# A change to a kernel

A Trainium2 kernel in raw Bass. Each change is traced through the code before it is run; then its result is given, and at the end why.

## The inputs

From the reference program:

~~~python
kernel_name = 'mk_xattn_seq_d4_seqx_r8_eb9bf3'
~~~

The reference program's inputs, by name, type and shape:

~~~text
x: float32 [8, 100, 256]
ctx_1024: float32 [8, 1444, 128]
pos_1xS: int32 [1, 100]
mask_BxS2_bk0: bool [8, 1444]
mask_BxS_ik0: int32 [8, 100]
L0_xattn_ln_q_g: float32 [256]
L0_xattn_ln_q_b: float32 [256]
L0_xattn_Wq: float32 [256, 1024]
L0_xattn_Wkv: float32 [128, 2048]
L0_xattn_Wo: float32 [1024, 256]
L0_xattn_attn_gate: float32 [1]
L0_xattn_ln_ff_g: float32 [256]
L0_xattn_ln_ff_b: float32 [256]
L0_xattn_W1: float32 [256, 1024]
L0_xattn_W2: float32 [1024, 256]
L0_xattn_ff_gate: float32 [1]
L1_xattn_ln_in_w: float32 [256]
L1_xattn_ln_post_attn_w: float32 [256]
L1_xattn_ln_post_cross_w: float32 [256]
L1_xattn_v_qkv: float32 [256, 768]
L1_xattn_l_qkv: float32 [256, 768]
L1_xattn_v_dense: float32 [256, 256]
L1_xattn_l_dense: float32 [256, 256]
L1_xattn_cq_w: float32 [256, 128]
L1_xattn_ckv_w: float32 [128, 256]
L1_xattn_cdense_w: float32 [128, 256]
L1_xattn_v_gate: float32 [256, 688]
L1_xattn_v_up: float32 [256, 688]
L1_xattn_v_down: float32 [688, 256]
L1_xattn_l_gate: float32 [256, 688]
L1_xattn_l_up: float32 [256, 688]
L1_xattn_l_down: float32 [688, 256]
L2_xattn_W_mem: float32 [256, 128]
L2_xattn_W_gate: float32 [256, 512]
L2_xattn_b_gate: float32 [256]
L2_xattn_norm_w: float32 [256]
L3_xattn_W_mem: float32 [256, 128]
L3_xattn_W_gate: float32 [256, 512]
L3_xattn_b_gate: float32 [256]
L3_xattn_norm_w: float32 [256]
~~~

## The kernel

This version passes the check below. Parts that the changes do not touch are left out, as marked.

~~~python
import numpy as np
import concourse.bass as bass
from concourse import mybir
from contextlib import ExitStack
FP32 = mybir.dt.float32
FP32R = mybir.dt.float32r
U8 = mybir.dt.uint8
I32 = mybir.dt.int32
ALU = mybir.AluOpType
ACT = mybir.ActivationFunctionType
AX = mybir.AxisListType
P = 128
B, S, D = 8, 100, 256
T = B * S
HALF = T // 2
C = D // P
# ... lines 17 to 20 left out
HD1, CHD1 = 16, 8
# ... lines 22 to 45 left out
LEAD = 1024
# ... lines 47 to 61 left out
def build_layers(nc, ins, out):
    ctx = ExitStack()
    with ctx:
# ... lines 65 to 71 left out
        work = sb("work", [P, 9160])
# ... lines 73 to 88 left out
        vm = sb("vm", [P, T])
# ... lines 90 to 96 left out
        ps = ctx.enter_context(nc.psum_tensor("ps", [P, 8, 512], FP32))
        mask_u8 = late[:, :].bitcast(U8)
        rot = late[:, 0:P]
        causal = late[0:S, P:P + S]
        rstat = late[0:S, P + S:P + S + 6 * HEADS].rearrange("p (j n) -> p j n", j=2)
        raw = work[:, 0:1536]
        outT = work[:, 1536:3136]
        bias = work[:, 3136:6024].rearrange("p (j k) -> p j k", j=2)
        rbc = work[:, 6024:7048].rearrange("p (j k) -> p j k", j=2)
        diag = work[:, 7048:7560].rearrange("p (j k) -> p j k", j=4)
        qb = work[:, 7560:9160].rearrange("p (j k) -> p j k", j=2)
        raw_narrow = wide[:, 5:7, :].rearrange("p u k -> p (u k)")[:, 0:1536]
        xe = work[:, 1536:4736].rearrange("p (e c t) -> p e c t", e=2, c=C)
# ... lines 110 to 115 stand in the diff
        wo = wflat[:, 0:2048].rearrange("p (c n) -> p c n", c=8)
        w1 = wflat[:, 2048:4096].rearrange("p (c n) -> p c n", c=C)
        w2 = wflat[:, 4096:6144].rearrange("p (c n) -> p c n", c=8)
        wqkv = wflat[:, 6144:9216].rearrange("p (e c n) -> p e c n", e=2, c=C)
        wcq = wflat[:, 9216:9472].rearrange("p (c n) -> p c n", c=C)
        wdn1 = wflat[:, 0:1024].rearrange("p (e c n) -> p e c n", e=2, c=C)
        kbd = wflat[:, 1024:4224].rearrange("p (j h q) -> p j h q", j=2, h=HEADS)
        sself = wflat[0:S, 4224:7424].rearrange("p (j h q) -> p j h q", j=2, h=HEADS)
        wgu = wflat[:, 0:5504].rearrange("p (g e c n) -> p g e c n", g=2, e=2, c=C)
# ... lines 125 to 137 left out
        qk = big[:, 0:4 * T].rearrange("p (c t) -> p c t", c=4)
# ... lines 139 to 144 left out
        hexp = big[:, 0:12 * HALF].rearrange("p (e c t) -> p e c t", e=2, c=FC1)
        mc = big[:, 0:2 * T].rearrange("p (c t) -> p c t", c=C)
        gate = big[:, 2 * T:4 * T].rearrange("p (c t) -> p c t", c=C)
        ctxT = xn
        rotated = work[:, 4736:5536].rearrange("p (j t) -> p j t", j=2)
# ... lines 150 to 156 left out
        VEC = {n: k for k, n in enumerate(
            ["ln_q_g", "ln_q_b", "ln_ff_g", "ln_ff_b", "ln_in", "ln_cross", "ln_post", "n2", "n3", "b2", "b3"])}
        def raw_ctx(l):
            return raw if len(ATTS[l]["groups"]) > 1 else raw_narrow
        def vcol(name, c):
            return vec[:, 2 * VEC[name] + c:2 * VEC[name] + c + 1]
# ... lines 163 to 172 left out
        load_rot = sem("load_rot")
# ... lines 174 to 184 left out
        norm_ok = sem("norm_ok")
        gates_ok = sem("gates_ok")
        DENSE = ["q0", "o0", "f1", "f2", "qk", "rt", "vt", "d1", "cq", "cd", "gu", "dn", "g2", "g3"]
        mm = {n: sem(f"{n}_mm") for n in DENSE}
        ev = {n: sem(f"{n}_ev") for n in DENSE}
        rt_s = sem("rt_s")
        xe_v = sem("xe_v")
        xe_l = sem("xe_l")
# ... lines 193 to 202 left out
        rope = sem("rope")
        sa_kbd = sem("sa_kbd")
        sa_s = sem("sa_s")
        sa_m = sem("sa_m")
# ... lines 207 to 215 left out
        sa_out = sem("sa_out")
        wcv_ok = sem("wcv_ok")
        stored = sem("stored")
        base = [{n: LEAD + B * sum(COUNTS[m][n] for m in range(l)) for n in A} for l in range(5)]
# ... lines 220 to 224 left out
        def wait(eng, l, name, i, j, k=0):
# ... lines 226 to 232 left out
        def plan(a, k, nxt, after_next=False):
# ... lines 234 to 244 left out
            return [(m * a["item_slots"] // n, it) for m, it in enumerate(items)]
# ... lines 246 to 261 left out
        def _(sp):
            for n in STARTED_BY["sync"]:
                sp.sem_inc(A[n], LEAD)
            sp.dma_start(x[:, :, :], ins["xT"]).then_inc(load_x, 16)
            for dst, src in [(vec[:, :], ins["vec"]), (ident[:, :], ins["ident"]),
# ... lines 267 to 270 left out
                sp.dma_start(dst, src).then_inc(load_consts, 16)
# ... lines 272 to 274 left out
            def attention_loads(l, ready):
                narrow = len(ATTS[l]["groups"]) == 1
                def load_ctxT(i, j):
                    wait(sp, l, "t_lo" if narrow else "n_lo", i, j - 1, 1)
                    carry_wait(sp, "loads")
                    sp.dma_start(raw[:, 0:SK], ins["ctxT"][bass.ds(sp.snap(i * 2 + j), 1), :, :]
                                 .rearrange("o p k -> p (o k)")).then_inc(A["raw_t"], 16)
                def load_queries(i, j):
                    b = sp.snap(i * 2 + j)
                    ready()
# ... lines 285 to 337 left out
            attention_loads(0, lambda: sp.wait_ge(ev["q0"], 16))
# ... lines 339 to 346 left out
            sp.dma_start(rot, ins["rot"]).then_inc(load_rot, 16)
            sp.dma_start(causal, ins["causal"]).then_inc(load_rot, 16)
# ... lines 349 to 354 left out
            attention_loads(1, lambda: sp.wait_ge(ev["cq"], 2))
# ... lines 356 to 361 left out
                sp.dma_start(wdown[:, e, 0:FC1 - 1, :], ins["down"][e, 0:(FC1 - 1) * P, :]
                             .rearrange("(c p) n -> p c n", p=P)).then_inc(load_down, 16)
                sp.dma_start(wdown[0:FF1 % P, e, FC1 - 1, :], ins["down"][e, (FC1 - 1) * P:FF1, :])\
                  .then_inc(load_down, 16)
            for l in (2, 3):
                if l == 2:
                    sp.wait_ge(mm["cd"], 4)
                else:
                    sp.wait_ge(mm["g2"], 4)
# ... lines 371 to 378 stand in the diff
        def _(pe):
            for n in STARTED_BY["tensor"]:
                pe.sem_inc(A[n], LEAD)
            pe.sem_inc(sa_ctt, LEAD)
            pe.sem_inc(sa_s, LEAD)
            pe.sem_inc(sa_c, LEAD)
            def bank(t, m):
                return ps[:, 4 * t + m % 4, 0:HALF]
            def half(ap, t):
                return ap[:, t * HALF:(t + 1) * HALF]
            def norm(n, centre):
                if centre:
                    for t in range(2):
                        if n == 0:
                            pe.wait_ge(load_x, 16)
                            pe.wait_ge(consts, 1)
                        else:
                            pe.wait_ge(ev["o0"], 2 * t + 2)
                        for c in range(C):
                            last = pe.matmul(bank(t, 0), ones[:, :], half(x[:, c, :], t), start=c == 0, stop=c == C - 1)
                        last.then_inc(mean_mm, 1)
                for t in range(2):
                    pe.wait_ge(squared, 2 * n + t + 1)
                    for c in range(C):
                        last = pe.matmul(bank(t, 1), ones[:, :], half(xn[:, c, :], t), start=c == 0, stop=c == C - 1)
                    last.then_inc(var_mm, 1)
            def dense(name, tiles, operands, ready):
                for t in range(2):
                    ready(t)
                    for m in range(tiles):
                        if m >= 4:
                            pe.wait_ge(ev[name], t * tiles + m - 3)
                        ops = operands(t, m)
                        rows = ops[0][0].shape[1]
                        for n, (w, v) in enumerate(ops):
                            last = pe.matmul(bank(t, m)[0:rows, :], w, v, start=n == 0, stop=n == len(ops) - 1)
                        last.then_inc(mm[name], 1)
            def attention(l):
# ... lines 417 to 420 left out
                def q_piece(i, j, xq):
# ... lines 422 to 431 left out
                    dst = ps[:, xq % 3, :]
                    if l == 0:
                        h0, h1 = a["q_pieces"][xq]
                        for n in range(h0, h1):
                            h = head_at(n)
                            r = DH0 * (h % 2)
                            last = pe.matmul(dst[:, (n - h0) * S:(n - h0 + 1) * S], wk0[r:r + DH0, h // 2, :],
                                             qb[r:r + DH0, p, (h // 2) * S:(h // 2 + 1) * S], start=True, stop=True)
                    elif l == 1:
                        last = pe.matmul(dst[:, 0:c1 - c0], wck, qbd1[:, c0:c1], start=True, stop=True)
                    else:
                        for c in range(C):
                            last = pe.matmul(dst[:, 0:S], wmem[:, c, :], qb[:, p, c * S:(c + 1) * S],
                                             start=c == 0, stop=c == C - 1)
                    last.then_inc(A["q_mm"], 1)
                def s_piece(i, j, g, u, jj):
# ... lines 448 to 463 left out
                    dst = ps[0:m, jj, 0:k1 - k0]
                    for r, (w, v) in enumerate([(qhi, thi), (qhi, tlo), (qlo, thi)]):
                        last = pe.matmul(dst, w[:, p, col:col + m], v[:, p, k0:k1], start=r == 0, stop=r == 2)
                    last.then_inc(A["s_mm"], 1)
                def t_tile(i, j, k, c):
# ... lines 469 to 472 left out
                    dst = ps[:, 3 + tt % ring, :]
                    off = 0
                    for ch in tiles[c]:
                        kr, ks = chunk_rows(ch), chunk_start(ch)
                        for u, rows in enumerate(groups[k]):
                            src = wide[0:rows, slot_of(a, k, u, j), ks:ks + kr]
                            last = pe.transpose(dst[0:kr, off:off + rows], src, ident[0:rows, 0:rows])
                            off += rows
                    last.then_inc(A["t_mm"], 1)
                def pv_tile(i, j, k, c):
# ... lines 483 to 489 left out
                    for n, ch in enumerate(tiles[c]):
                        kr = chunk_rows(ch)
                        for r, (lh, rh) in enumerate([(nhi, pthi), (nhi, ptlo), (nlo, pthi)]):
# ... lines 493 to 496 left out
                def rb(i, j, k):
# ... lines 498 to 503 left out
                    for u, rows in enumerate(groups[k]):
# ... lines 505 to 534 left out
                def step(i, j, k, nxt, before=None, after_next=False):
                    last = k == ngr - 1
                    items = plan(a, k, nxt, after_next)
                    for s in range(nt + 2):
# ... lines 539 to 545 left out
                        if before is not None and s - a["c_slot"] in range(a["c_pieces"]):
# ... lines 547 to 580 left out
            norm(0, True)
            def ready(t):
                pe.wait_ge(norm_ok, 2 * t + 2)
                if t == 0:
                    pe.wait_ge(load_w0, 48)
                    pe.wait_ge(cossin_ok, 1)
            dense("q0", 8, lambda t, m: [(wq[:, c, m * P:(m + 1) * P], half(xn[:, c, :], t)) for c in range(C)], ready)
            pe.wait_ge(ev["q0"], 16)
            attention(0)
            def ready(t):
                pe.wait_ge(A["c_ev"], done(0, "c_ev"))
                pe.wait_ge(load_wo, 16)
            dense("o0", 2, lambda t, m: [(wo[:, c, m * P:(m + 1) * P], half(big8[:, c, :], t)) for c in range(8)], ready)
            norm(1, True)
            def ready(t):
                pe.wait_ge(norm_ok, 4 + 2 * t + 2)
                pe.wait_ge(load_w12, 32)
            dense("f1", 8, lambda t, m: [(w1[:, c, m * P:(m + 1) * P], half(xn[:, c, :], t)) for c in range(C)], ready)
            def ready(t):
                pe.wait_ge(ev["f1"], 8 * t + 8)
            dense("f2", 2, lambda t, m: [(w2[:, c, m * P:(m + 1) * P], half(big8[:, c, :], t)) for c in range(8)], ready)
            norm(2, False)
            def experts(w, t, m, n=P):
                return [(w[:, e, c, m * P:m * P + n], half(xe[:, e, c, :], t)) for e in range(2) for c in range(C)]
            def ready(t):
# ... lines 606 to 623 stand in the diff
                    pe.wait_ge(sa_m, i * 8 + (LEAD + 4 * (j - 1) + n + 1))
                    last = pe.matmul(ps[0:S, n, 0:4 * S], qsb[:, j % 2, n // 2, :], kbd[:, j % 2, 4 * n:4 * n + 4, :],
                                     start=True, stop=True)
                    last.then_inc(sa_s, 1)
            def sa_transposes(i, j):
                pe.wait_ge(sa_e, i * 2 + (LEAD + j + 1))
                for n in range(4):
                    pe.wait_ge(sa_pt, i * 8 + (LEAD + 4 * j + n - 1))
                    for h in range(4):
# ... lines 633 to 635 left out
            def sa_values(i, j):
                pe.wait_ge(sa_pt, i * 8 + (LEAD + 4 * j + 4))
                pe.wait_ge(sa_ct, i * 2 + (LEAD + j))
                for h in range(HEADS):
                    last = pe.matmul(ps[0:S, 6, h * HD1:(h + 1) * HD1], ptself[:, h, :],
                                     vtok[:, bass.ds(i * 2 + j, 1), h * HD1:(h + 1) * HD1].rearrange("p o d -> p (o d)"),
                                     start=True, stop=True)
                last.then_inc(sa_c, 1)
            def sa_turn(i, j):
                pe.wait_ge(sa_ct, i * 2 + (LEAD + j + 1))
                pe.wait_ge(sa_out, i * 2 + (LEAD + j))
# ... lines 647 to 652 stand in the diff
            sa_values(0, 0)
            with pe.Fori(0, B // 2 - 1) as i:
                for j in (1, 2):
                    sa_scores(i, j + 1)
                    sa_transposes(i, j)
                    sa_turn(i, j - 1)
                    sa_values(i, j)
            sa_transposes(B // 2 - 1, 1)
            sa_turn(B // 2 - 1, 0)
            sa_values(B // 2 - 1, 1)
            sa_turn(B // 2 - 1, 1)
            def ready(t):
                pe.wait_ge(xe_l, 2 + t + 1)
                pe.wait_ge(load_d1, 32)
# ... lines 667 to 673 stand in the diff
            pe.wait_ge(load_w1att, 32)
            attention(1)
            def ready(t):
                pe.wait_ge(A["c_ev"], done(1, "c_ev"))
                pe.wait_ge(load_cd, 16)
            dense("cd", 2, lambda t, m: [(wcd[:, m * P:(m + 1) * P], half(cT, t))], ready)
            norm(4, False)
            for t in range(2):
                if t == 0:
                    pe.wait_ge(load_gu, 64)
                pe.wait_ge(xe_l, 4 + t + 1)
                for m in range(FC1):
# ... lines 686 to 688 left out
                    for g in range(2):
                        for n in range(4):
                            e, c = n // 2, n % 2
                            last = pe.matmul(ps[0:rows, 4 * t + (2 * m + g) % 4, 0:HALF],
                                             wgu[:, g, e, c, m * P:m * P + rows], half(xe[:, e, c, :], t),
# ... lines 694 to 697 left out
                pe.wait_ge(ev["gu"], t * FC1 + FC1)
                for m in range(C):
                    for n in range(2 * FC1):
                        e, c = n // FC1, n % FC1
                        rows = min(P, FF1 - c * P)
                        last = pe.matmul(bank(t, m), wdown[0:rows, e, c, m * P:(m + 1) * P], hexp[0:rows, e, c, :],
                                         start=n == 0, stop=n == 2 * FC1 - 1)
                    last.then_inc(mm["dn"], 1)
            for l in (2, 3):
                name = f"g{l}"
                pe.wait_ge(load_w23, 48 * (l - 1))
# ... lines 709 to 715 stand in the diff
                dense(name, 2, lambda t, m: [(wgate[:, n, m * P:(m + 1) * P], half((x if n < 2 else mc)[:, n % 2, :], t))
                                             for n in range(4)], ready)
                norm(l + 3, False)
        @block.scalar
        def _(act):
            for n in STARTED_BY["scalar"]:
                act.sem_inc(A[n], LEAD)
            act.sem_inc(sa_e, LEAD)
            act.sem_inc(sa_pt, LEAD)
            act.sem_inc(sa_out, LEAD)
            def bank(t, m):
                return ps[:, 4 * t + m % 4, 0:HALF]
            def tok(ap, t):
                return ap[:, :, t * HALF:(t + 1) * HALF]
            def norm(n, centre, eps):
                for t in range(2):
                    if centre:
                        act.wait_ge(centred, 2 * n + t + 1)
                        src = xc
                    else:
                        x_ready(n, t)
                        src = x
                    act.activation(tok(xn, t), tok(src, t), ACT.Square).then_inc(squared, 1)
                for t in range(2):
                    act.wait_ge(var_mm, 2 * n + t + 1)
                    act.activation(rstd[:, t * HALF:(t + 1) * HALF], bank(t, 1), ACT.Sqrt, bias=eps[:, 0:1],
                                   scale=1.0 / D)\
                       .then_inc(std_ok, 1)
            def x_ready(n, t):
                if n == 2:
                    act.wait_ge(ev["f2"], 2 * t + 2)
                elif n == 3:
                    act.wait_ge(ev["d1"], 2 * t + 2)
                elif n == 4:
                    act.wait_ge(ev["cd"], 2 * t + 2)
                else:
                    act.wait_ge(fuse, 4 * (n - 5) + 2 * t + 2)
            def attention(l):
# ... lines 754 to 756 left out
                scale = 1.0 if l < 2 else D ** -0.5
                def q_hi(i, j, xq):
                    wait(act, l, "q_mm", i, j, xq + 1)
                    c0, c1 = q_cols(a, xq)
                    act.activation(qhi[:, j % 2, c0:c1], ps[:, xq % 3, 0:c1 - c0], ACT.Copy, scale=scale)\
                       .then_inc(A["q_hi"], 1)
                def p_exp(i, j, g, u):
# ... lines 764 to 766 left out
                    act.activation(wide[0:m, s, :], wide[0:m, s, :], ACT.Exp, bias=negmax[0:m, s:s + 1], scale=-1.0,
                                   accum_out=den[0:m, s:s + 1]).then_inc(A["p_exp"], 1)
                def pt_hi(i, j, k, c):
# ... lines 770 to 774 left out
                    act.activation(pthi[0:kr, tt % ring, 0:w], ps[0:kr, 3 + tt % ring, 0:w], ACT.Copy)\
                       .then_inc(A["pt_hi"], 1)
                def rb_out(i, j, k):
# ... lines 778 to 781 left out
                    act.activation(rbc[:, g_par, 0:w], ps[:, 7, 0:w], ACT.Copy).then_inc(A["rb_sb"], 1)
                def c_out(i, j, xq):
                    b = i * 2 + j
                    wait(act, l, "c_mm", i, j, xq + 1)
                    if l == 0:
                        dst, w = big8[:, 4 * xq:4 * xq + 4, bass.ds(b * S, S)], 4
                    elif l == 1:
                        dst, w = cT[:, bass.ds(b * S, S)].unsqueeze(1), 1
                    else:
                        dst, w = mc[:, :, bass.ds(b * S, S)], 2
                    act.activation(dst, ps[:, 7, 0:w * S].rearrange("p (c t) -> p c t", c=w), ACT.Copy)\
                       .then_inc(A["c_ev"], 1)
                def step(i, j, k, nxt, before=None, after_next=False):
# ... lines 795 to 797 left out
                    for s in range(nt + 2):
# ... lines 799 to 806 left out
                        if before is not None and s - a["c_slot"] in range(a["c_pieces"]):
# ... lines 808 to 839 left out
            norm(0, True, eps5)
            act.wait_ge(consts, 2)
            for t in range(2):
                for m in range(8):
                    act.wait_ge(mm["q0"], 8 * t + m + 1)
                    act.activation(big8[:, m, t * HALF:(t + 1) * HALF], bank(t, m), ACT.Copy, scale=DH0 ** -0.5)\
                       .then_inc(ev["q0"], 1)
            attention(0)
            norm(1, True, eps5)
            for t in range(2):
                for m in range(8):
                    act.wait_ge(mm["f1"], 8 * t + m + 1)
                    act.activation(big8[:, m, t * HALF:(t + 1) * HALF], bank(t, m), ACT.Gelu).then_inc(ev["f1"], 1)
            norm(2, False, eps6)
# ... lines 854 to 860 stand in the diff
            def sa_exp(i, j):
                act.wait_ge(sa_sub, i * 2 + (LEAD + j + 1))
                act.activation(sself[:, j % 2, :, :], sself[:, j % 2, :, :], ACT.Exp).then_inc(sa_e, 1)
            def sa_copies(i, j):
                for n in range(4):
                    act.wait_ge(sa_t, i * 8 + (4 * j + n + 1))
                    if n == 0:
                        act.wait_ge(sa_c, i * 2 + (LEAD + j))
                    act.activation(ptself[:, 4 * n:4 * n + 4, :], ps[0:S, 4 + n % 2, 0:4 * S]
                                   .rearrange("p (h q) -> p h q", h=4), ACT.Copy).then_inc(sa_pt, 1)
            def sa_result(i, j):
                act.wait_ge(sa_ctt, i * 2 + (LEAD + j + 1))
                act.activation(ctxT[:, :, bass.ds((i * 2 + j) * S, S)],
                               ps[:, 7, 0:2 * S].rearrange("p (c t) -> p c t", c=C), ACT.Copy).then_inc(sa_out, 1)
# ... lines 875 to 885 left out
            norm(3, False, eps6)
            for t in range(2):
                act.wait_ge(mm["cq"], t + 1)
                act.activation(cq[:, t * HALF:(t + 1) * HALF], bank(t, 0), ACT.Copy, scale=float(np.float32(CHD1 ** -0.5)))\
                   .then_inc(ev["cq"], 1)
            attention(1)
            norm(4, False, eps6)
            for t in range(2):
                for m in range(FC1):
# ... lines 895 to 898 left out
                    act.activation(gsilu[0:rows, m % 2, :], ps[0:rows, 4 * t + (2 * m) % 4, 0:HALF], ACT.Silu)\
                       .then_inc(gu_silu, 1)
            for l in (2, 3):
                attention(l)
                name = f"g{l}"
                for t in range(2):
                    for m in range(C):
                        act.wait_ge(mm[name], 2 * t + m + 1)
                        act.activation(gate[:, m, t * HALF:(t + 1) * HALF], bank(t, m), ACT.Sigmoid,
                                       bias=vcol(f"b{l}", m)).then_inc(ev[name], 1)
                norm(l + 3, False, eps6)
        @block.vector
        def _(dve):
            for n in STARTED_BY["vector"]:
                dve.sem_inc(A[n], LEAD)
            for s_ in (sa_m, sa_x, sa_sub, sa_den, sa_ct):
                dve.sem_inc(s_, LEAD)
            steps = [0]
            def chain(ins):
                steps[0] += 1
                ins.then_inc(norm_step, 1)
                dve.wait_ge(norm_step, steps[0])
            def bank(t, m):
                return ps[:, 4 * t + m % 4, 0:HALF]
            def tok(ap, t):
# ... lines 924 to 930 stand in the diff
                        dve.scalar_tensor_tensor(tok(xc, t), both(bank(t, 0)), -1.0 / D, tok(x, t), ALU.mult, ALU.add)\
                           .then_inc(centred, 1)
                src = xc if centre else x
                for t in range(2):
# ... lines 935 to 947 stand in the diff
                        dve.wait_ge(mm[name], 2 * t + m + 1)
                        xs = x[:, m, t * HALF:(t + 1) * HALF]
                        if gcol is None:
                            dve.tensor_tensor(xs, bank(t, m), xs, ALU.add).then_inc(ev[name], 1)
# ... lines 952 to 962 stand in the diff
                nu = sum(len(g) for g in groups)
                nt, ngr = len(tiles), len(groups)
                scale = 1.0 if l < 2 else D ** -0.5
                def t_hi(i, j):
                    wait(dve, l, "s_mm", i, j - 1, 0)
                    wait(dve, l, "raw_t", i, j, 16)
                    dve.tensor_copy(thi[:, j % 2, :], raw[:, 0:SK]).then_inc(A["t_hi"], 1)
                def n_hi(i, j):
# ... lines 971 to 973 left out
                def t_lo(i, j):
                    wait(dve, l, "t_hi", i, j, 1)
                    dve.tensor_tensor(tlo[:, j % 2, :], raw[:, 0:SK], thi[:, j % 2, :].bitcast(FP32), ALU.subtract)\
                       .then_inc(A["t_lo"], 1)
                def make_bias(i, j):
                    if l == 0:
                        wait(dve, l, "raw_m", i, j, 16)
                        dve.tensor_scalar(bias[:, j % 2, :], mask_u8, BIG, -BIG, ALU.mult, ALU.add)\
                           .then_inc(A["bias"], 1)
                def q_lo(i, j, xq):
                    c0, c1 = q_cols(a, xq)
                    wait(dve, l, "q_hi", i, j, xq + 1)
                    dve.scalar_tensor_tensor(qlo[:, j % 2, c0:c1], ps[:, xq % 3, 0:c1 - c0], scale,
                                             qhi[:, j % 2, c0:c1].bitcast(FP32), ALU.mult, ALU.subtract)\
                       .then_inc(A["q_lo"], 1)
                def s_neg(i, j, g, u, jj):
# ... lines 990 to 1001 left out
                    dve.tensor_tensor_reduce(out=wide[0:m, s, k0:k1], in0=ps[0:m, jj, 0:k1 - k0],
                                             in1=bias[0:m, j % 2 if l == 0 else 0, k0:k1], scale=-1.0, scalar=FMAX,
                                             op0=ALU.add, op1=ALU.min, accum_out=negmin3[0:m, s, jj:jj + 1])\
# ... lines 1005 to 1015 left out
                def pt_lo(i, j, k, c):
# ... lines 1017 to 1020 left out
                    dve.tensor_tensor(ptlo[0:kr, tt % ring, 0:w], ps[0:kr, 3 + tt % ring, 0:w],
                                      pthi[0:kr, tt % ring, 0:w].bitcast(FP32), ALU.subtract).then_inc(A["pt_lo"], 1)
                def o_ev(i, j, k):
# ... lines 1024 to 1030 left out
                    dve.tensor_tensor(outT[:, c0:c0 + w], ps[:, 6, 0:w], rbc[:, g_par, 0:w], ALU.mult)\
# ... lines 1032 to 1089 left out
                            step(i, j, k, True, True)
                for j in range(2):
                    for k in range(ngr):
                        step(B // 2 - 1, j, k, j == 0)
            dve.wait_ge(cossin_mm, 1)
            dve.tensor_copy(cossin[:, :, :], ps[:, 7, 0:2 * S].rearrange("p (n s) -> p n s", n=2)).then_inc(cossin_ok, 1)
            norm(0, True, "ln_q_g", "ln_q_b")
            attention(0)
            dve.wait_ge(gates_ok, 1)
# ... lines 1099 to 1106 stand in the diff
                    q4 = qk[:, m, t * HALF:(t + 1) * HALF].rearrange("p (b s) -> p b s", s=S)
                    r4 = rotated[:, n % 2, :].rearrange("p (b s) -> p b s", s=S)
                    cos4 = cossin[:, 0, :].unsqueeze(1).to_broadcast([P, 4, S])
                    sin4 = cossin[:, 1, :].unsqueeze(1).to_broadcast([P, 4, S])
                    dve.wait_ge(mm["rt"], n + 1)
                    if n >= 2:
                        dve.wait_ge(rope, 2 * (n - 1))
                    dve.tensor_tensor(r4, bank(t, m).rearrange("p (b s) -> p b s", s=S), sin4, ALU.mult).then_inc(rt_s, 1)
# ... lines 1115 to 1125 stand in the diff
                for n in range(4):
                    dve.wait_ge(sa_s, i * 8 + (LEAD + 4 * j + n + 1))
                    if n == 0:
                        dve.wait_ge(sa_pt, i * 8 + (LEAD + 4 * j - 4))
                    dve.tensor_tensor(s_[:, 4 * n:4 * n + 4, :],
                                      ps[0:S, n, 0:4 * S].rearrange("p (h q) -> p h q", h=4),
                                      causal.unsqueeze(1).to_broadcast([S, 4, S]), ALU.add).then_inc(sa_m, 1)
                dve.wait_ge(sa_m, i * 8 + (LEAD + 4 * j + 4))
                dve.tensor_reduce(smax, s_, AX.X, ALU.max).then_inc(sa_x, 1)
                dve.wait_ge(sa_x, i * 2 + (LEAD + j + 1))
                dve.tensor_tensor(s_, s_, smax.unsqueeze(2).to_broadcast([S, HEADS, S]), ALU.subtract).then_inc(sa_sub, 1)
            def sa_norm(i, j):
                ssum, srec = rstat[:, j % 2, HEADS:2 * HEADS], rstat[:, j % 2, 2 * HEADS:3 * HEADS]
                dve.wait_ge(sa_e, i * 2 + (LEAD + j + 1))
                dve.tensor_reduce(ssum, sself[:, j % 2, :, :], AX.X, ALU.add).then_inc(sa_den, 1)
                dve.wait_ge(sa_den, i * 4 + (LEAD + 2 * j + 1))
                dve.reciprocal(srec, ssum).then_inc(sa_den, 1)
                dve.wait_ge(sa_den, i * 4 + (LEAD + 2 * j + 2))
                dve.wait_ge(sa_ctt, i * 2 + (LEAD + j))
                dve.wait_ge(sa_c, i * 2 + (LEAD + j + 1))
                dve.tensor_tensor(ctok.rearrange("p (h d) -> p h d", h=HEADS),
                                  ps[0:S, 6, 0:D].rearrange("p (h d) -> p h d", h=HEADS),
                                  srec.unsqueeze(2).to_broadcast([S, HEADS, HD1]), ALU.mult).then_inc(sa_ct, 1)
            sa_soft(0, 0)
            with dve.Fori(0, B // 2 - 1) as i:
                for j in range(2):
                    sa_soft(i, j + 1)
                    sa_norm(i, j)
# ... lines 1154 to 1166 stand in the diff
                    rows = min(P, FF1 - m * P)
                    dve.wait_ge(mm["gu"], 2 * n + 2)
                    dve.wait_ge(gu_silu, n + 1)
                    if n >= 1:
                        dve.wait_ge(ev["gu"], n)
                    dve.tensor_tensor(hgu[0:rows, :], ps[0:rows, 4 * t + (2 * m + 1) % 4, 0:HALF],
                                      gsilu[0:rows, m % 2, :], ALU.mult).then_inc(gu_h, 1)
                for m in range(C):
                    dve.wait_ge(mm["dn"], 2 * t + m + 1)
                    xs = x[:, m, t * HALF:(t + 1) * HALF]
                    dve.tensor_tensor(xs, bank(t, m), xs, ALU.add).then_inc(ev["dn"], 1)
            for l in (2, 3):
                attention(l)
                name = f"g{l}"
                for t in range(2):
                    for m in range(C):
                        dve.wait_ge(ev[name], 2 * t + m + 1)
                        gs = gate[:, m, t * HALF:(t + 1) * HALF]
                        xs = x[:, m, t * HALF:(t + 1) * HALF]
                        chain(dve.tensor_tensor(gs, gs, mc[:, m, t * HALF:(t + 1) * HALF], ALU.mult))
                        if m == 0:
                            dve.wait_ge(mm[name], 2 * t + 2)
                        dve.tensor_tensor(xs, xs, gs, ALU.add).then_inc(fuse, 1)
                norm(l + 3, False, f"n{l}", None, dst=x)
        @block.gpsimd
        def _(pool):
            for n in STARTED_BY["gpsimd"]:
                pool.sem_inc(A[n], LEAD)
            pool.sem_inc(sa_kbd, LEAD)
# ... lines 1196 to 1200 left out
            pool.memset(vm[:, :], 0.0)
# ... lines 1202 to 1205 left out
            pool.tensor_scalar(pos_neg, pos_f, 0.0, float(S), ALU.is_lt, ALU.mult).then_inc(pos_ok, 1)
            pool.wait_ge(pos_ok, 2)
            pool.tensor_tensor(pos_f, pos_f, pos_neg, ALU.add).then_inc(pos_ok, 1)
            pool.wait_ge(pos_ok, 3)
            pool.tensor_scalar(pos_f, pos_f, 0.0, float(S - 1), ALU.max, ALU.min).then_inc(pos_ok, 1)
            pool.wait_ge(pos_ok, 4)
            pool.tensor_scalar(onehot, pos_f[0:S, :], vec[0:S, 22:23], None, ALU.is_equal).then_inc(pos_ok, 1)
            pool.tensor_scalar(tt_one.rearrange("p b s -> p (b s)"), tt_i, 1.0, None, ALU.is_equal).then_inc(vm_step, 1)
            pool.wait_ge(vm_step, 1)
            pool.tensor_tensor(vm[:, :].rearrange("p (b s) -> p b s", b=B)[:, :, 0:S - 1],
# ... lines 1216 to 1226 stand in the diff
                ngr = len(groups)
                def t_lo(i, j):
                    wait(pool, l, "t_hi", i, j, 1)
                    pool.tensor_tensor(tlo[:, j % 2, :], raw[:, 0:SK], thi[:, j % 2, :].bitcast(FP32), ALU.subtract)\
                        .then_inc(A["t_lo"], 1)
                def n_lo(i, j):
                    wait(pool, l, "n_hi", i, j, 1)
                    pool.tensor_tensor(nlo[:, j % 2, :, :], raw_ctx(l).rearrange("p (c d) -> p c d", c=CHUNKS),
                                       nhi[:, j % 2, :, :].bitcast(FP32), ALU.subtract).then_inc(A["n_lo"], 1)
                def make_qbd(i, j):
                    if l == 1:
                        wait(pool, l, "q_mm", i, j, 0)
                        wait(pool, l, "q_in", i, j, 16)
                        pool.tensor_tensor(qbd1.rearrange("p (h q) -> p h q", h=HEADS),
                                           qb[:, j % 2, 0:S].unsqueeze(1).to_broadcast([P, HEADS, S]),
                                           hmask16[:, :].unsqueeze(2).to_broadcast([P, HEADS, S]), ALU.mult)\
                            .then_inc(A["qbd"], 1)
                def make_diag(i, j, g, u):
# ... lines 1245 to 1249 left out
                    pool.tensor_tensor(diag[0:m, u, 0:m], ident[0:m, 0:m], rdn[0:m, s:s + 1].to_broadcast([m, m]),
                                       ALU.mult).then_inc(A["diag"], 1)
# ... lines 1252 to 1266 left out
                    t_lo(0, 0)
                n_lo(0, 0)
                for u in range(len(groups[0])):
                    make_diag(0, 0, 0, u)
                with pool.Fori(0, B // 2 - 1) as i:
                    for j in range(2):
                        for k in range(ngr):
                            step(i, j, k, True)
                for j in range(2):
# ... lines 1276 to 1282 stand in the diff
                pool.tensor_copy(qsb[:, j, :, :], qk[:, 0:C, now])
                for c in range(C):
                    ins_ = pool.tensor_tensor(kbd[:, j, 8 * c:8 * c + 8, :],
                                              qk[:, 2 + c, now].unsqueeze(1).to_broadcast([P, 8, S]),
                                              hmask8[:, :].unsqueeze(2).to_broadcast([P, 8, S]), ALU.mult)
                ins_.then_inc(sa_kbd, 1)
            pool.wait_ge(rope, 16)
# ... lines 1290 to 1296 stand in the diff
            pool.tensor_copy(watt[:, 0:16 * (P + CHD1)].rearrange("p (h n) -> p h n", h=HEADS)[:, :, 0:CHD1],
                             wcv.rearrange("p (h d) -> p h d", h=HEADS)).then_inc(wcv_ok, 1)
# ... lines 1299 to 1305 stand in the diff
                for m in range(FC1):
                    n = t * FC1 + m
                    rows = min(P, FF1 - m * P)
                    pool.wait_ge(gu_h, n + 1)
                    pool.tensor_tensor(hexp[0:rows, 0, m, :], hgu[0:rows, :], vm[0:rows, t * HALF:(t + 1) * HALF],
                                       ALU.mult).then_inc(gu_v, 1)
                    pool.wait_ge(gu_v, n + 1)
                    pool.tensor_tensor(hexp[0:rows, 1, m, :], hgu[0:rows, :], hexp[0:rows, 0, m, :],
                                       ALU.subtract).then_inc(ev["gu"], 1)
            for l in (2, 3):
# ... lines 1316 to 1322 stand in the diff
def _columns(v):
    return v.reshape(C, P).T
def _chunks(w):
    return w.reshape(-1, P, w.shape[1]).transpose(1, 0, 2)
def _constants():
    f = np.float32
    d = np.arange(P) % HD1
    rot = np.zeros((P, P), f)
    rot[(np.arange(P) // HD1) * HD1 + (d + HD1 // 2) % HD1, np.arange(P)] = 1
    inv = (f(1.0) / f(10000.0) ** (np.arange(0, HD1, 2).astype(f) / f(HD1))).astype(f)
    ang = np.outer(np.arange(S).astype(f), inv).astype(f)[:, d % (HD1 // 2)]
    sign = np.where(d < HD1 // 2, f(-1), f(1))
    return dict(
        ident=np.eye(P, dtype=f), rot=rot, postab=np.concatenate([np.cos(ang), np.sin(ang) * sign], 1).astype(f),
        hmask8=(np.arange(P)[:, None] // HD1 == np.arange(8)[None]).astype(f),
        hmask16=(np.arange(P)[:, None] // CHD1 == np.arange(HEADS)[None]).astype(f),
        causal=np.where(np.tril(np.ones((S, S), bool)), f(0), f(-BIG)).astype(f))
def kernel(**inputs):
# ... lines 1341 to 1350 left out
    arrays = dict(
        xT=g["x"].reshape(T, D).T.reshape(C, P, T).transpose(1, 0, 2), ctx=ctx, ctxT=ctx.transpose(0, 2, 1),
# ... lines 1353 to 1376 left out
~~~

## The check

Each version is built for the chip and then run in the instruction-level simulator with its race detector on. The run must end, and the outputs must be finite and agree with the reference within bounds. A version can fail by a data race, a semaphore race, a deadlock, NaN or inf, wrong values, a read of memory that it has not written, or a refusal by the build. The simulator fills memory that was never written with NaN and refuses most reads of bytes that still belong to an earlier tile.

## Change 1, to the kernel above

~~~diff
--- before.py
+++ after.py
@@ -110,6 +110,7 @@
         xn = work[:, 4736:6336].rearrange("p (c t) -> p c t", c=C)
         xc = work[:, 6336:7936].rearrange("p (c t) -> p c t", c=C)
         rstd = work[:, 7936:8736]
+        rmask = work[:, 6336:7136].rearrange("p (e t) -> p e t", e=2)
         vtok = work[0:S, 6336:8384].rearrange("p (b d) -> p b d", b=B)
         wflat = wide[:, :, :].rearrange("p u k -> p (u k)")
         wq = wflat[:, 0:2048].rearrange("p (c n) -> p c n", c=C)
@@ -371,8 +372,8 @@
                 sp.dma_start(wmem, ins["wmem"][l - 2]).then_inc(load_w23, 16)
                 sp.dma_start(wmemT, ins["wmemT"][l - 2]).then_inc(load_w23, 16)
                 sp.dma_start(wgate, ins["wgate"][l - 2]).then_inc(load_w23, 16)
-                attention_loads(l, (lambda: sp.wait_ge(ev["dn"], 4)) if l == 2 else (lambda: sp.wait_ge(norm_ok, 24)))
-            sp.wait_ge(norm_ok, 28)
+                attention_loads(l, (lambda: sp.wait_ge(ev["dn"], 4)) if l == 2 else (lambda: sp.wait_ge(norm_ok, 16)))
+            sp.wait_ge(norm_ok, 20)
             sp.dma_start(out, x[:, :, :]).then_inc(stored, 16)
             sp.wait_ge(stored, 16)
         @block.tensor
@@ -606,18 +607,17 @@
                 pe.wait_ge(xe_l, t + 1)
                 pe.wait_ge(load_qkv, 48)
             dense("qk", 4, lambda t, m: experts(wqkv, t, m), ready)
+            def ready(t):
+                pe.wait_ge(ev["qk"], 4 * t + 4)
+                pe.wait_ge(load_rot, 32)
+            dense("rt", 4, lambda t, m: [(rot, half(qk[:, m, :], t))], ready)
             for b in range(B):
-                if b % 4 == 0:
-                    pe.wait_ge(ev["qk"], 4 * (b // 4) + 4)
+                pe.wait_ge(rt_s, b + 1)
                 for n in range(4):
                     e, c = n // 2, n % 2
                     last = pe.matmul(ps[0:S, b, 0:D], xe[:, e, c, b * S:(b + 1) * S], wqkv[:, e, c, 2 * D:3 * D],
                                      start=n == 0, stop=n == 3)
                 last.then_inc(mm["vt"], 1)
-            def ready(t):
-                pe.wait_ge(ev["vt"], 4 * t + 4)
-                pe.wait_ge(load_rot, 32)
-            dense("rt", 4, lambda t, m: [(rot, half(qk[:, m, :], t))], ready)
             def sa_scores(i, j):
                 pe.wait_ge(sa_kbd, i * 2 + (LEAD + j + 1))
                 for n in range(4):
@@ -647,6 +647,7 @@
                 for c in range(C):
                     last = pe.transpose(ps[:, 7, c * S:(c + 1) * S], ctok[:, c * P:(c + 1) * P], ident[0:S, 0:S])
                 last.then_inc(sa_ctt, 1)
+            pe.wait_ge(ev["vt"], 8)
             sa_scores(0, 0)
             sa_scores(0, 1)
             sa_transposes(0, 0)
@@ -667,7 +668,7 @@
             dense("d1", 2, lambda t, m: experts(wdn1, t, m), ready)
             norm(3, False)
             def ready(t):
-                pe.wait_ge(norm_ok, 12 + 2 * t + 2)
+                pe.wait_ge(norm_ok, 8 + 2 * t + 2)
             dense("cq", 1, lambda t, m: [(wcq[:, c, :], half(xn[:, c, :], t)) for c in range(C)], ready)
             pe.wait_ge(ev["cq"], 2)
             pe.wait_ge(wcv_ok, 1)
@@ -709,7 +710,7 @@
                 if l == 2:
                     pe.wait_ge(ev["dn"], 4)
                 else:
-                    pe.wait_ge(norm_ok, 24)
+                    pe.wait_ge(norm_ok, 16)
                 attention(l)
                 def ready(t):
                     pe.wait_ge(A["c_ev"], done(l, "c_ev"))
@@ -854,7 +855,8 @@
             for t in range(2):
                 for m in range(4):
                     act.wait_ge(mm["qk"], 4 * t + m + 1)
-                    act.activation(qk[:, m, t * HALF:(t + 1) * HALF], bank(t, m), ACT.Copy).then_inc(ev["qk"], 1)
+                    act.activation(qk[:, m, t * HALF:(t + 1) * HALF], bank(t, m), ACT.Copy,
+                                   scale=HD1 ** -0.5 if m < C else 1.0).then_inc(ev["qk"], 1)
             for b in range(B):
                 act.wait_ge(mm["vt"], b + 1)
                 act.activation(vtok[:, b, :], ps[0:S, b, 0:D], ACT.Copy).then_inc(ev["vt"], 1)
@@ -924,7 +926,9 @@
                 return ap[:, :, t * HALF:(t + 1) * HALF]
             def both(ap):
                 return ap.unsqueeze(1).to_broadcast([P, C, HALF])
-            def norm(n, centre, g, bvec, dst=xn):
+            def half(ap, c, t):
+                return ap[:, c, t * HALF:(t + 1) * HALF]
+            def norm(n, centre, g, bvec, dst=xn, experts=False):
                 if centre:
                     for t in range(2):
                         dve.wait_ge(mean_mm, 2 * n + t + 1)
@@ -935,13 +939,23 @@
                     r = rstd[:, t * HALF:(t + 1) * HALF]
                     dve.wait_ge(std_ok, 2 * n + t + 1)
                     chain(dve.reciprocal(r, r))
-                    chain(dve.tensor_tensor(tok(dst, t), tok(src, t), both(r), ALU.mult))
+                    if experts:
+                        rv, rl = rmask[:, 0, :], rmask[:, 1, :]
+                        chain(dve.tensor_tensor(rv, r, vm[:, t * HALF:(t + 1) * HALF], ALU.mult))
+                        chain(dve.tensor_tensor(rl, r, rv, ALU.subtract))
+                        for e, re in enumerate((rv, rl)):
+                            for c in range(C):
+                                last = dve.scalar_tensor_tensor(xe[:, e, c, t * HALF:(t + 1) * HALF], half(src, c, t),
+                                                                vcol(g, c), re, ALU.mult, ALU.mult)
+                            last.then_inc((xe_v, xe_l)[e], 1)
+                        continue
                     for c in range(C):
-                        d = dst[:, c, t * HALF:(t + 1) * HALF]
-                        if bvec is None:
-                            dve.tensor_scalar(d, d, vcol(g, c), None, ALU.mult).then_inc(norm_ok, 1)
-                        else:
-                            dve.tensor_scalar(d, d, vcol(g, c), vcol(bvec, c), ALU.mult, ALU.add).then_inc(norm_ok, 1)
+                        d = half(dst, c, t)
+                        last = dve.scalar_tensor_tensor(d, half(src, c, t), vcol(g, c), r, ALU.mult, ALU.mult)
+                        if bvec is not None:
+                            chain(last)
+                            last = dve.tensor_scalar(d, d, vcol(bvec, c), None, ALU.add)
+                        last.then_inc(norm_ok, 1)
             def residual(name, gcol=None):
                 for t in range(2):
                     for m in range(C):
@@ -952,11 +966,6 @@
                         else:
                             dve.scalar_tensor_tensor(xs, bank(t, m), tgate[:, gcol:gcol + 1], xs, ALU.mult, ALU.add)\
                                .then_inc(ev[name], 1)
-            def expert_tokens(n, src, src_ready):
-                for t in range(2):
-                    src_ready(t)
-                    dve.tensor_tensor(tok(xe[:, 0, :, :], t), tok(src, t), both(vm[:, t * HALF:(t + 1) * HALF]), ALU.mult)\
-                       .then_inc(xe_v, 1)
             def attention(l):
                 a = ATTS[l]
                 groups, tiles, ring = a["groups"], a["tiles"], a["ring"]
@@ -1099,8 +1108,7 @@
             residual("o0", 0)
             norm(1, True, "ln_ff_g", "ln_ff_b")
             residual("f2", 1)
-            norm(2, False, "ln_in", None)
-            expert_tokens(0, xn, lambda t: dve.wait_ge(norm_ok, 8 + 2 * t + 2))
+            norm(2, False, "ln_in", None, experts=True)
             for t in range(2):
                 for m in range(4):
                     n = 4 * t + m
@@ -1115,11 +1123,7 @@
                     dve.tensor_tensor(q4, q4, cos4, ALU.mult).then_inc(rope, 1)
                     dve.wait_ge(rope, 2 * n + 1)
                     dve.wait_ge(rt_s, n + 1)
-                    if m < 2:
-                        chain(dve.tensor_tensor(q4, q4, r4, ALU.add))
-                        dve.tensor_scalar(q4, q4, HD1 ** -0.5, None, ALU.mult).then_inc(rope, 1)
-                    else:
-                        dve.tensor_tensor(q4, q4, r4, ALU.add).then_inc(rope, 1)
+                    dve.tensor_tensor(q4, q4, r4, ALU.add).then_inc(rope, 1)
             def sa_soft(i, j):
                 s_ = sself[:, j % 2, :, :]
                 smax = rstat[:, j % 2, 0:HEADS]
@@ -1154,13 +1158,15 @@
             sa_soft(B // 2 - 1, 1)
             sa_norm(B // 2 - 1, 0)
             sa_norm(B // 2 - 1, 1)
-            expert_tokens(1, ctxT, lambda t: dve.wait_ge(sa_out, LEAD + 4 * t + 4))
+            for t in range(2):
+                dve.wait_ge(sa_out, LEAD + 4 * t + 4)
+                dve.tensor_tensor(tok(xe[:, 0, :, :], t), tok(ctxT, t), both(vm[:, t * HALF:(t + 1) * HALF]), ALU.mult)\
+                   .then_inc(xe_v, 1)
             residual("d1")
             norm(3, False, "ln_cross", None)
             attention(1)
             residual("cd")
-            norm(4, False, "ln_post", None)
-            expert_tokens(2, xn, lambda t: dve.wait_ge(norm_ok, 16 + 2 * t + 2))
+            norm(4, False, "ln_post", None, experts=True)
             for t in range(2):
                 for m in range(FC1):
                     n = t * FC1 + m
@@ -1216,11 +1222,6 @@
                                tt_one[:, :, 0:S - 1], tt_one[:, :, 1:S], ALU.mult).then_inc(consts, 1)
             def tok(ap, t):
                 return ap[:, :, t * HALF:(t + 1) * HALF]
-            def expert_tokens(n, src):
-                for t in range(2):
-                    pool.wait_ge(xe_v, 2 * n + t + 1)
-                    pool.tensor_tensor(tok(xe[:, 1, :, :], t), tok(src, t), tok(xe[:, 0, :, :], t), ALU.subtract)\
-                        .then_inc(xe_l, 1)
             def attention(l):
                 a = ATTS[l]
                 groups = a["groups"]
@@ -1276,7 +1277,6 @@
                     for k in range(ngr):
                         step(B // 2 - 1, j, k, j == 0)
             attention(0)
-            expert_tokens(0, xn)
             def make_kbd(i, j):
                 now = bass.ds((i * 2 + j) * S, S)
                 pool.wait_ge(sa_s, i * 8 + (LEAD + 4 * j - 4))
@@ -1290,7 +1290,10 @@
             with pool.Fori(0, B // 2) as i:
                 for j in range(2):
                     make_kbd(i, j)
-            expert_tokens(1, ctxT)
+            for t in range(2):
+                pool.wait_ge(xe_v, 2 + t + 1)
+                pool.tensor_tensor(tok(xe[:, 1, :, :], t), tok(ctxT, t), tok(xe[:, 0, :, :], t), ALU.subtract)\
+                    .then_inc(xe_l, 1)
             pool.wait_ge(load_w1att, 32)
             pool.memset(watt[:, 0:2048], 0.0).then_inc(wcv_step, 1)
             pool.wait_ge(wcv_step, 1)
@@ -1299,7 +1302,6 @@
             pool.wait_ge(ev["cq"], 2)
             pool.memset(bias[:, 0, :], 0.0).then_inc(bias_zero, 1)
             attention(1)
-            expert_tokens(2, xn)
             for t in range(2):
                 if t == 1:
                     pool.wait_ge(mm["dn"], 2)
@@ -1316,7 +1318,7 @@
                 if l == 2:
                     pool.wait_ge(mm["gu"], 4 * FC1)
                 else:
-                    pool.wait_ge(norm_ok, 24)
+                    pool.wait_ge(norm_ok, 16)
                 pool.memset(bias[:, 0, :], 0.0).then_inc(bias_zero, 1)
                 attention(l)
     return nc
~~~

### Trace

1. The diff, hunk by hunk.
- `rmask = work[:, 6336:7136]`, as two blocks of 400 columns, is new. It aliases `xc`, `vtok`, and the rbc and diag views.
- SP: `norm_ok` targets go from 24/28 to 16/20.
- PE: dense "rt" moves before vt. vt waits `rt_s >= b + 1`, and rt waits `ev["qk"]`. `pe.wait_ge(ev["vt"], 8)` comes before `sa_scores`. The cq target becomes 8+2t+2 and the layer 3 target 16.
- ACT: the qk copy scales m<2 by `HD1 ** -0.5`.
- DVE: `norm` fuses gain with rstd, and `experts=True` writes both halves of `xe` and increments `xe_v` and `xe_l`. `expert_tokens` goes, and the rope scale goes.
- Pool: `expert_tokens(0)` and `(2)` go, (1) is written inline, and the layer 3 target is 16.

2. `norm_ok` counts. The expert branch ends in `continue`, so norms 2 and 4 add nothing. Norms 0, 1, 3, 5 and 6 add 4 each, giving running totals of 4, 8, 12, 16 and 20. f1 waits 4+2t+2 = 6, 8, within norm 1. cq waits 10, 12, within norm 3. Layer 3 waits 16, which is norm 5, and the store waits 20, which is norm 6. With a bias, `chain(last)` puts `norm_step` on the first instruction and `norm_ok` goes on the new `tensor_scalar`, so there is one increment per c. All printed targets fit. Left-out SP lines may hold other waits.

3. Does the DVE expert branch read what it has just written? `chain(dve.reciprocal(r, r))`, then rv chained, then rl chained, then four `scalar_tensor_tensor`. Each read after a write has a `norm_step` wait between. The Trainium skill (VectorE) warns that the DRAIN does not make a same-engine read-after-write safe; the chains supply that semaphore.
For t=1, rv is overwritten after the t=0 products read it. The t=1 chained reciprocal stands between: it is later on a strict FIFO engine and its completion is awaited, so the four reads are over. Rl is written one chain later still.

4. Operands of the new form. `half(src, c, t)` is [128,400] SBUF, `vcol` is [128,1], and `re` or `r` is [128,400]. All start at partition 0 and there is no PSUM input. In place on `x` for norms 5 and 6, input and output are the same slice. The value (src·g)·r equals the old (src·r)·g up to rounding, and the bias follows after a chain. rl = r − r·mask is r or 0 exactly.

5. Who else uses columns 6336:7136? In norm 2, `xc` was last read in norm 1 by ACT Square and by DVE. DVE waited `std_ok` of norm 1, which follows those Squares through PE. Afterwards ACT writes `vtok` (6336:8384, also over rstd). That copy waits `mm["vt"]` b+1, the matmul waits `rt_s` b+1, and the first `rt_s` increment comes after all of norm 2 on DVE. Ordered.
In norm 4, rbc is read by DVE itself and diag by PE. DVE's `residual("cd")` waits `mm["cd"]`, which PE issues after `c_ev` is done, so those users are past. qb starts at 7560. The layer 2 Pool bias memset waits `mm["gu"]` 4*FC1, and ACT reaches `attention(2)` only after the gu Silu copies. Closed on both sides.

6. Could the writes of `xe` (1536:4736) by DVE hit live outT or bias? Norm 2 follows o0 and f2, and norm 4 follows cd. outT's PE reads precede `c_ev`, and bias is read by DVE. At norm 2 no Pool work on `xe` remains.
`rotated` (4736:5536) lies over `xn`. In norm 2 `xn` now holds only squares, read by the var matmuls before `std_ok`. ACT's ctxT writes come only after rope 16, kbd and the scores.

7. `xe_l` now has two incrementing engines. Values 1, 2 come from DVE norm 2. Pool gives 3, 4 after `xe_v >= 3, 4`; the third `xe_v` increment is DVE's ctxT product, later than its `xe_l` 1, 2. DVE gives 5, 6 in norm 4, after `mm["d1"]`, for which PE waited `xe_l` 3, 4. PE waits t+1, 2+t+1 and 4+t+1. Every group is ordered before the next, so no wait can be met by a foreign increment. `xe_v` reaches 3 only by the ctxT product, since norm 2 gives exactly two. In norms 2 and 4 PE waits only `xe_l` for both halves; the e=0 writes are earlier on the DVE FIFO than the e=1 increment.

8. PSUM in the reordered part. qk t=0 fills banks 0–3 and t=1 fills 4–7.
- rt t=0 waits `ev["qk"]` 4: banks 0–3 are copied out and `qk` is written. t=1 waits 8 for banks 4–7.
- DVE reads bank n (n = 4t+m) and increments `rt_s` to n+1.
- vt b=0 waits 1 and writes bank 0; b=3 waits 4, bank 3; b=7 waits 8, bank 7. The bank index equals n each time, so the DVE read is complete.
- ACT then reads bank b after `mm["vt"]` b+1.
- `sa_scores(0,0)` writes banks 0–3 after `ev["vt"]` 8. That wait also orders `vtok` and the later uses of banks 4–7.
Each bank has one party at a time.

9. Deadlock? PE rt needs ACT's qk copies, which need only mm qk. DVE rope needs mm rt; vt needs `rt_s`; `ev["vt"]` needs mm vt. DVE does not wait on vt before `sa_soft`. No cycle appears.

10. Rope arithmetic and counts. The cos product gives rope 2n+1 and the add gives 2n+2, for every m. Waits `2 * n + 1` and `2 * (n - 1)` still match and the total is 16. Rotation is linear, and 0.25 on q (m<2, as qsb takes `qk[:, 0:C]`) is a power of two. The rot matmul reads `qk` before DVE overwrites it, by the `mm["rt"]` n+1 wait.

11. New overlap: after rope 16 Pool may run `make_kbd` while vt and the `vtok` copies are still running. kbd is wflat 1024:4224 and `wqkv` begins at 6144, so they are disjoint. sself (4224:7424) does overlap `wqkv`, but its writes wait `sa_s`, after vt in PE order. qsb's place is in left-out lines, and so are the gates of the SP loads for d1 and layer 1. A gate there on `mm["rt"]` would mean something different now; the printed lines show no fault.

12. Removed Pool waits. `make_kbd` has rope 16, and the hexp work has `gu_h`, which follows norm 4 on DVE. The inline block keeps `xe_v` 3, 4 and reads ctxT after DVE's `sa_out` wait.

13. Forecast. Nothing printed fails. The riskiest new access is vt overwriting bank b while DVE may still read rt there; `pe.wait_ge(rt_s, b + 1)` closes it. The remaining doubt is the unseen place of qsb and the unseen load gates. The version should pass.

Verdict before the run: it passes the check (chance of passing: 83 in 100).

### Result

The version passed the check.

## Why change 1 passed

A near version failed with a data race:

~~~text
PsumBankConflict: PSUM bank conflict (core 0): PE WRITE(ps) and the earlier Activation READ(ps) both use PSUM bank 0, partitions 0-31, and nothing orders them: the earlier instruction is Activation instruction #638 and engine PE is only synchronized with Activation instructions through #637.
Prior Instruction I-9881 : ACT Activation wait:S[vt_mm]>=1 out=[dt.float32@work_set+6336:[[9160, 100], [1, 256]]] in=[dt.float32@ps_set:[[4096, 100], [1, 256]], 0, 1, 0] func=ActivationFunctionType.Copy  update:S[vt_ev]++1
[cut]
~~~

From that version to this one:

~~~diff
--- before.py
+++ after.py
@@ -648,4 +648,5 @@
                     last = pe.transpose(ps[:, 7, c * S:(c + 1) * S], ctok[:, c * P:(c + 1) * P], ident[0:S, 0:S])
                 last.then_inc(sa_ctt, 1)
+            pe.wait_ge(ev["vt"], 8)
             sa_scores(0, 0)
             sa_scores(0, 1)
~~~

The riskiest place is the hand-over of PSUM banks after the reordering. In the kernel before the change, dense "rt" stood between the vt matmuls and `sa_scores`, and its `pe.wait_ge(ev["vt"], 4 * t + 4)` made PE wait for ACT's eight `vtok` copies. The change puts vt last, so its matmuls, b = 0 to 7, fill banks 0 to 7 and `sa_scores(0, 0)` comes next, writing `ps[0:S, n, 0:4 * S]` in banks 0 to 3. Its own first wait, on `sa_kbd`, follows Pool and the DVE rope, not the ACT copies.

`pe.wait_ge(ev["vt"], 8)` closes this. The near version lacks only that line. Its message names the ACT copy from bank 0 into work column 6336, which waits `vt_mm` >= 1 and raises `vt_ev`: the copy for b = 0. The colliding PE write is cut from the message; it is likely the first score matmul.

The deciding rule comes from the Trainium skill's PSUM page: two engines on one bank and quadrant must be kept apart by a semaphore. The message enforces the same rule. On the other side, `pe.wait_ge(rt_s, b + 1)` keeps each vt write behind DVE's read of bank b.

On a chip. No chip run of this version is shown, and a pass in the simulator leaves that open.

The trace in hindsight. The forecast was right. Step 8 decided it: it names bank n for each rt read, bank b for each vt write, and `ev["vt"]` 8 as the order before the scores. Step 13 ranked the `rt_s` side as riskiest, while the near run shows the `ev["vt"]` side breaking when its line is absent. Steps 2, 11 and 13 left open SP waits, load gates and the place of qsb in lines left out; the pass settles those for the simulator only.

To carry over. When matmul groups that share PSUM banks are reordered, list the evacuation waits that the moved group carried and check that the instructions now following the other group still wait for its evacuation.
